# A change to a kernel

A Trainium2 kernel in Tile for eight cores. Each change is traced through the code before it is run; then its result is given, and at the end why.

## The inputs

From the reference program:

~~~python
kernel_name = 'mk_adaln_d1_jaxref_r8_3c0ce7'
~~~

The reference program's inputs, by name, type and shape, before any split over the cores:

~~~text
L0_attn_hidden_states: bfloat16 [1, 2048, 256]
L0_attn_in_proj_w: bfloat16 [1024, 256]
L0_attn_conv_w: bfloat16 [512, 1, 4]
L0_attn_conv_b: bfloat16 [512]
L0_attn_x_proj_w: bfloat16 [160, 512]
L0_attn_dt_proj_w: bfloat16 [512, 128]
L0_attn_dt_proj_b: bfloat16 [512]
L0_attn_A_log: bfloat16 [512, 16]
L0_attn_D: bfloat16 [512]
L0_attn_out_proj_w: bfloat16 [256, 512]
L0_ffn_gate_w: bfloat16 [64, 256]
L0_ffn_gu_w: bfloat16 [64, 128, 256]
L0_ffn_dp_w: bfloat16 [64, 256, 64]
L0_ffn_sh_gate_w: bfloat16 [64, 256]
L0_ffn_sh_up_w: bfloat16 [64, 256]
L0_ffn_sh_down_w: bfloat16 [256, 64]
L0_ffn_sh_gate1_w: bfloat16 [1, 256]
L0_c: bfloat16 [1, 256]
L0_wmod: bfloat16 [256, 1536]
~~~

## The kernel

This version passes the check below. Lines that stand in the diff are not repeated here, as marked.

~~~python
import concourse.bass as bass
from concourse import mybir
from contextlib import ExitStack
F = mybir.ActivationFunctionType
A = mybir.AluOpType
AX = mybir.AxisListType
f32 = mybir.dt.float32
bf = mybir.dt.bfloat16
hf = mybir.dt.float16
# ... lines 10 to 19 stand in the diff
        "L0_ffn_gu_w": (X, None, None),
        "L0_ffn_dp_w": (X, None, None),
        "L0_attn_A_log": (X, None),
        "L0_attn_D": (X,),
    }
def kernel(tc, ins, outs):
    nc = tc.nc
    out = outs[0]
    v, s, g_, pe = nc.vector, nc.scalar, nc.gpsimd, nc.tensor
    x_in = ins["L0_attn_hidden_states"]
    pid = nc.partition_id()
    with ExitStack() as st:
        cst = st.enter_context(tc.sbuf_pool(name="cst", bufs=1))
        dram = st.enter_context(tc.tile_pool(name="dram", bufs=1, space=bass.MemoryType.DRAM))
        frx = ExitStack()
        fr = frx.enter_context(tc.sbuf_pool(name="fr", bufs=1))
        def T(shape, dt, name):
# ... lines 37 to 43 stand in the diff
        Bb = T([128, 8, 256], hf, "Bb")
        Cb = T([128, 8, 256], hf, "Cb")
# ... lines 46 to 52 stand in the diff
        xh = FT([4, 256], bf, "xh")
        nc.sync.dma_start(out=xh[:], in_=x_in[0, bass.ds((pid * 256 + 2044) % 2048, 4), :])
        c_t = FT([128, 2], bf, "c_t")
        nc.scalar.dma_start(out=c_t[:], in_=ins["L0_c"][:, :].rearrange("o (k p) -> p (o k)", p=128))
        wmod = FT([128, 2, 1536], bf, "wmod")
        wmv = ins["L0_wmod"][:, :].rearrange("(k p) m -> p k m", p=128)
        nc.scalar.dma_start(out=wmod[:, :, 0:512], in_=wmv[:, :, 0:512])
        ipw = FT([128, 2, 4, 256], bf, "ipw")
        nc.sync.dma_start(out=ipw[:], in_=ins["L0_attn_in_proj_w"][:, :].rearrange("(t p m) h -> p t m h", t=2, m=4))
        xw = ins["L0_attn_x_proj_w"]
        xpw = FT([128, 512], bf, "xpw")
        nc.sync.dma_start(out=xpw[:], in_=xw[0:128, :])
        xpb = FT([32, 512], bf, "xpb")
        nc.sync.dma_start(out=xpb[:], in_=xw[128:160, :])
        dpw = FT([128, 4, 128], bf, "dpw")
        nc.sync.dma_start(out=dpw[:], in_=ins["L0_attn_dt_proj_w"][:, :].rearrange("(p m) r -> p m r", m=4))
        nc.sync.dma_start(out=wmod[:, :, 512:1536], in_=wmv[:, :, 512:1536])
        gun = FT([128, 4, 2, 256], bf, "gun")
        guv = ins["L0_ffn_gu_w"][:, :, :].rearrange("(p e) (t i) h -> t e i p h", e=2, t=2)
        for t in range(2):
            for e in range(2):
                nc.sync.dma_start(out=gun[64 * e:64 * e + 64, :, t, :], in_=guv[t, e])
        dpn = FT([128, 2, 8, 64], bf, "dpn")
        for m in range(2):
            nc.sync.dma_start(out=dpn[:, m], in_=ins["L0_ffn_dp_w"][:, 128 * m:128 * m + 128, :].rearrange("e p i -> p e i"))
        opw = FT([128, 2, 512], bf, "opw")
        nc.sync.dma_start(out=opw[:], in_=ins["L0_attn_out_proj_w"][:, :].rearrange("(m p) c -> p m c", p=128))
        xb = T([128, 3, 256], bf, "xb")
        xv = x_in[0, :, :].rearrange("(c r j) f -> r j c f", c=4, r=8)
        for h in range(2):
            nc.sync.dma_start(out=xb[64 * h:64 * h + 64, 0:1, :], in_=xv[bass.ds(pid, 1), :, h:h + 1, :].squeeze(0))
            nc.sync.dma_start(out=xb[64 * h:64 * h + 64, 1:3, :], in_=xv[bass.ds(pid, 1), :, 2:4, :].squeeze(0))
        idf = T([128, 128], f32, "idf")
        g_.memset(idf[:], 0.0)
        mhalf = T([128, 4], f32, "mhalf")
        g_.memset(mhalf[:], -0.5)
# ... lines 89 to 109 stand in the diff
        s.activation(dum[:], mhalf[:, 0:1], F.Silu)
        idb = T([128, 128], bf, "idb")
# ... lines 112 to 117 stand in the diff
            sm = sems.pop(0)
            inc = cc.remote_dma_broadcast_einops(dst, src, remote_sem=sm, **kw)
            cc.wait_inc(sm, inc, acquire=[dst])
        PAT = "R (S a) b c -> S (a b) R c"
        AG = "R p f -> S p R f"
        fps = ExitStack()
        pp = fps.enter_context(tc.psum_pool(name="ps0", bufs=1))
        ppt = fps.enter_context(tc.psum_pool(name="pst", bufs=2))
        ppf = fps.enter_context(tc.psum_pool(name="psf", bufs=4))
        def trans(srcs, idn=idb):
            p = ppt.tile([128, 1024], bf, name="ptr")
            o = 0
            for a, M, K in srcs:
                pe.transpose(p[0:M, o:o + K], a, idn[0:K, 0:K])
                o += K
            return p
# ... lines 134 to 141 stand in the diff
        v.bn_stats(st6[0:4, 2, :], xh[:])
# ... lines 143 to 165 stand in the diff
            pm = pp.tile([128, 8, 3], f32, name="pm")
            for m in range(lo, hi):
# ... lines 168 to 200 stand in the diff
        for h in range(2):
            p = fp()
            for mm in range(2):
                m = 2 * h + mm
                for k in range(2):
                    pe.matmul(p[:, 256 * mm:256 * mm + 256], ipT[:, 1, k, 128 * m:128 * m + 128], hT[:, k, 4:260], start=(k == 0), stop=(k == 1))
# ... lines 207 to 236 stand in the diff
            pe.matmul(px[:, 0:256], xpT[:, k, :], us[:, k, :], start=(k == 0), stop=(k == 3))
        dtr = FT([128, 256], hf, "dtr")
        v.tensor_copy(dtr[:], px[:, 0:256])
        pbc = fp()
        Bl = FT([128, 256], hf, "Bl")
        Cl = FT([128, 256], hf, "Cl")
        for q in range(2):
            for k in range(4):
                pe.matmul(pbc[:, 256 * q:256 * q + 256], xbT[:, k, 128 * q:128 * q + 128], us[:, k, :], start=(k == 0), stop=(k == 3))
        for h in range(2):
            p = fp()
            for mm in range(2):
                m = 2 * h + mm
                pe.matmul(p[:, 256 * mm:256 * mm + 256], dtbv[:, m, :], on1b[:], start=True, stop=False)
                pe.matmul(p[:, 256 * mm:256 * mm + 256], dtT[:, 128 * m:128 * m + 128], dtr[:], start=False, stop=True)
            s.activation(dt[:, 2 * h:2 * h + 2, :].rearrange("p m t -> p (m t)"), p[:], F.Softplus)
        v.tensor_scalar(Bl[:], pbc[:, 0:256], 1.0 / 32.0, None, A.mult)
        xch(Bb[:], Bl[:], repeat=AG)
        xch(dt_r[:], dt[:], rearrange=PAT)
# ... lines 256 to 276 stand in the diff
        mn = FT([128, 16], f32, "mn")
        v.tensor_reduce(mn[:], idf[:].rearrange("p (d n) -> p n d", n=16), axis=AX.X, op=A.add)
        stk = T([128, 64], f32, "stk")
        v.tensor_tensor(stk[:], idf[:, 0:64], idf[:, 64:128], A.add)
        alh = FT([64, 16], hf, "alh")
        v.tensor_copy(alh[:], al[:])
        pA = pp.tile([128, 8, 16], f32, name="pm")
        for g in range(8):
            pe.matmul(pA[:, g, :], sel[:, 128 * g:128 * g + 128], alh[:], start=True, stop=True)
        am = FT([128, 8, 16], f32, "am")
        v.tensor_tensor(am[:], pA[:], mn[:].unsqueeze(1).broadcast_to([128, 8, 16]), A.mult)
        alc = FT([128, 8], f32, "alc")
        v.tensor_reduce(alc[:], am[:], axis=AX.X, op=A.add)
        ae = FT([128, 8], f32, "ae")
        s.activation(ae[:], alc[:], F.Exp)
        Acol = T([128, 8], f32, "Acol")
        v.tensor_scalar(Acol[:], ae[:], -1.0, None, A.mult)
        dDf = FT([64, 1], f32, "dDf")
# ... lines 295 to 300 stand in the diff
        gab = []
        for i, q in enumerate((2, 5)):
            t1 = FT([128, 2], f32, "gt1%d" % i)
            t2 = FT([128, 2], f32, "gt2%d" % i)
            gg = T([128, 2], f32, "gg%d" % i)
            v.scalar_tensor_tensor(t1[:], mod[:, q, :], -1.0, mod[:, q, :], A.mult, A.max)
            v.tensor_scalar(t2[:], mod[:, q, :], 0.0, 2.0, A.is_ge, A.mult)
            v.tensor_scalar(t1[:], t1[:], 0.25, None, A.max)
            v.scalar_tensor_tensor(gg[:], t2[:], -1.0, t1[:], A.add, A.mult)
            gab.append(gg)
        ga, gb = gab
# ... lines 312 to 322 stand in the diff
        woT = T([64, 8, 256], bf, "woT")
        for h in range(2):
            p = trans([(og[:, m, 64 * R:64 * R + 64], 64, 128) for R in range(4 * h, 4 * h + 4) for m in range(2)])
            (s.copy if h else v.tensor_copy)(woT[:, 4 * h:4 * h + 4, :].rearrange("p r h -> p (r h)"), p[0:64, :])
        gwT = T([128, 2, 65], f32, "gwT")
        shT = T([128, 2, 128], bf, "shT")
        p = ppt.tile([128, 1024], bf, name="ptr")
        for k in range(2):
            pe.transpose(p[:, 66 * k:66 * k + 65], gwn[:, 128 * k:128 * k + 128], idb[0:65, 0:65])
            pe.transpose(p[:, 256 + 128 * k:384 + 128 * k], shn[:, 128 * k:128 * k + 128], idb[:])
        for k in range(2):
            s.copy(gwT[:, k, :], p[:, 66 * k:66 * k + 65])
        s.copy(shT[:].rearrange("p k m -> p (k m)"), p[:, 256:512])
        sdg = FT([128, 2, 64], bf, "sdg")
        for m in range(2):
            v.tensor_scalar(sdg[:, m, :], sdn[:, m, :], gb[:, m:m + 1], None, A.mult)
        sdT = T([64, 256], bf, "sdT")
        p = trans([(sdg[:, m, :], 64, 128) for m in range(2)])
        s.copy(sdT[:], p[0:64, 0:256])
        fps.close()
        Bf = Bb[:].rearrange("p r t -> p (r t)")
        Cf = Cb[:].rearrange("p r t -> p (r t)")
        dtf = dt_r[:].rearrange("p r t -> p (r t)")
        usf = us_r[:].rearrange("p r t -> p (r t)")
        sgf = sg_r[:].rearrange("p r t -> p (r t)")
        frx.close()
        sx = ExitStack()
        sp = st.enter_context(tc.sbuf_pool(name="sc", bufs=3))
        ap_ = st.enter_context(tc.sbuf_pool(name="ap", bufs=LA + 1))
        bp = st.enter_context(tc.sbuf_pool(name="bp", bufs=4))
        hp = st.enter_context(tc.sbuf_pool(name="hp", bufs=10))
        dtep = st.enter_context(tc.sbuf_pool(name="dtep", bufs=2))
        mo = st.enter_context(tc.sbuf_pool(name="mo", bufs=1))
        mo2 = st.enter_context(tc.sbuf_pool(name="mo2", bufs=2))
        ppm = st.enter_context(tc.psum_pool(name="psm", bufs=1))
        ppg = st.enter_context(tc.psum_pool(name="psg", bufs=3))
        ppd = st.enter_context(tc.psum_pool(name="psd", bufs=2))
# ... lines 360 to 368 stand in the diff
            dte[c] = t
        def exp_u(i):
            c, g = divmod(i, 8)
            pd = ppd.tile([128, CH], f32, name="pd")
            pe.matmul(pd[:], sel[:, 128 * g:128 * g + 128], dtf[:, c * CH:(c + 1) * CH], start=True, stop=True)
            aq[i] = ap_.tile([128, CH], f32, name="a")
            s.activation(aq[i][:], pd[:], F.Exp, scale=Acol[:, g:g + 1])
        def b_u(i):
            c, g = divmod(i, 8)
            bq[i] = bp.tile([128, CH], hf, name="b")
            g_.tensor_tensor(bq[i][:], dte[c][:, g, :], Bf[:, c * CH:(c + 1) * CH], A.mult)
# ... lines 380 to 397 stand in the diff
            for R in range(8):
                for h in range(2):
# ... lines 400 to 409 stand in the diff
            g_.tensor_tensor(r[:], ve[:], mhalf[:, 0:1], A.pow)
            yield
            xn2 = mo.tile([128, 256], f32, name="xn2")
            v.tensor_scalar(xn2[:], x1[:], m2[:, 0:1], r[:], A.subtract, A.mult)
            pt = ppm.tile([128, 2, 128], f32, name="po")
            for k in range(2):
                pe.transpose(pt[:, k, :], xn2[:, 128 * k:128 * k + 128], idf[:])
            h2f = mo.tile([128, 2, 128], f32, name="h2f")
            h2 = mo2.tile([128, 2, 128], hf, name="h2")
            for k in range(2):
                s.activation(h2f[:, k, :], pt[:, k, :], F.Identity, bias=mod[:, 3, k:k + 1], scale=cb1[:, k:k + 1])
            g_.tensor_copy(h2[:], h2f[:])
            yield
            pl = ppm.tile([128, 65], f32, name="po")
            for k in range(2):
# ... lines 425 to 434 stand in the diff
            s.activation(th[:], pl[:, 64:65], F.Tanh, scale=0.5)
            ex = mo.tile([128, 64], f32, name="ex")
            s.activation(ex[:], pl[:, 0:64], F.Exp, bias=nm[:])
            yield
# ... lines 439 to 449 stand in the diff
            else:
                for h in range(2):
                    hs = slice(64 * h, 64 * h + 64)
                    v.tensor_scalar(W2[hs, :, 0:4, :], em[hs, 32 * h:32 * h + 32].rearrange("t (r p e) -> t p r e", p=4, e=2), ri[hs, :], wsc, A.mult, A.mult)
            yield
            nq = 8 if big else 4
            def gu(q, t):
                pg = ppg.tile([128, 512], f32, name="pg")
                p_, r0_ = (q // 2, 4 * (q % 2)) if big else (q, 0)
# ... lines 459 to 468 stand in the diff
                pe.matmul(psh[:], h2[:, k, :], shT[:, k, :], start=(k == 0), stop=(k == 1))
            S = mo2.tile([128, 8, 512], hf, name="S")
            ssh = mo.tile([128, 64], hf, name="ssh")
            if silu:
                s.activation(ssh[:], psh[:, 0:64], F.Silu)
            else:
                s.activation(ssh[:], psh[:, 0:64], F.Tanh, scale=0.5)
            ush = mo.tile([128, 64], hf, name="ush")
            s.copy(ush[:], psh[:, 64:128])
            if not silu:
                gsh = mo.tile([128, 64], hf, name="gsh")
                v.scalar_tensor_tensor(gsh[:], ssh[:], 1.0, psh[:, 0:64], A.add, A.mult)
                ssh = gsh
            tsh = mo.tile([128, 64], bf, name="tsh")
            if silu:
                for q in range(nq):
# ... lines 485 to 491 stand in the diff
            tshT = mo.tile([64, 128], bf, name="tshT")
            s.copy(tshT[:], pst[:])
            pout = ppm.tile([128, 256], f32, name="pout")
            pe.matmul(pout[0:128 if big else 64, :], tshT[:, 0:128 if big else 64], sdT[:], start=True, stop=False)
            yield
            pend = []
            def down(q, tT):
# ... lines 499 to 508 stand in the diff
                v.tensor_tensor(t2[:], sw[:], u16[:], A.mult)
                pt2 = ppg.tile([128, 4, 128], bf, name="pg")
# ... lines 511 to 517 stand in the diff
                if q < nq:
                    if silu:
                        sq = S[:, q, :]
                    else:
                        pg = gu(q, 0)
                        tq = mo2.tile([128, 512], hf, name="tq")
                        s.activation(tq[:], pg[:], F.Tanh, scale=0.5)
                        s_ = mo2.tile([128, 512], hf, name="s_")
                        v.scalar_tensor_tensor(s_[:], tq[:], 1.0, pg[:], A.add, A.mult)
                        sq = s_[:]
                    pu = gu(q, 1)
                    u16 = mo2.tile([128, 512], hf, name="u16")
                    s.copy(u16[:], pu[:])
                    Wq = (W2[:, q // 2, 4 * (q % 2):4 * (q % 2) + 4, :] if big else W2[:, q, 0:4, :]).rearrange("p r e -> p (r e)")
                    sw = mo2.tile([128, 512], hf, name="sw")
                    g_.tensor_tensor(sw[:].rearrange("p (e i) -> p e i", i=64), sq.rearrange("p (e i) -> p e i", i=64),
                                     Wq.unsqueeze(2).broadcast_to([128, 8, 64]), A.mult)
                nd = None
                if m_ is not None:
                    nd = (m_[0], mid(*m_))
                if d_ is not None:
                    down(*d_)
                d_ = nd
                m_ = (q, sw, u16) if q < nq else None
                yield
            ob = mo2.tile([128, 256], bf, name="ob")
            if big:
                v.tensor_tensor(ob[:], pout[:], x1[:], A.add)
                src = ob[:]
            else:
                of = mo.tile([128, 256], f32, name="of")
                v.scalar_tensor_tensor(of[:], x1[:], 0.5, pout[:], A.mult, A.add)
                pf = ppm.tile([64, 256], f32, name="po")
                pe.matmul(pf[:], stk[:], of[:], start=True, stop=True)
                v.tensor_copy(ob[0:64, :], pf[:])
                src = ob[0:64, :]
            xch(o_r[b][:], src, repeat=AG)
            if big:
                for h in range(2):
# ... lines 557 to 586 stand in the diff
~~~

## The check

Each version is built for the chip and then run in the instruction-level simulator with its race detector on. The run must end, and the outputs must be finite and agree with the reference within bounds. A version can fail by a data race, a semaphore race, a deadlock, NaN or inf, wrong values, a read of memory that it has not written, or a refusal by the build. The simulator fills memory that was never written with NaN and refuses most reads of bytes that still belong to an earlier tile. Tile gives a tile its slot at its first write; tiles of one tag take their slots in the order in which the code first writes them, while other ready work may be reordered; a deadlock over slots is found when the kernel is built. The race detector takes semaphore waits and drains, with what follows from them, as order. Queue order serves between TensorE's matmuls and transposes, except in the row-tile case below; on another engine it does not order a compute instruction's write after an earlier compute instruction's read, whatever the distance. It also counts as data races, when nothing orders them, two engines on one PSUM bank and 32-partition quadrant, reads included; two matmuls from different row tiles of one tiling mode into one bank and quadrant; and two Pool instructions in which different Q7 cores both read or both write the same 16 partitions, the cores being counted from each operand's start partition. A wait on an engine's compute instruction covers its earlier compute instructions. Most reads of SBUF or PSUM bytes last written under another tensor's name are refused, padding included.

## Change 1, to the kernel above

~~~diff
--- before.py
+++ after.py
@@ -10,10 +10,10 @@
 NCH = 4
 CH = 512
 YS = 1024.0
-LA = 7
-WX = {1: 0, 3: 1, 5: 2, 7: 3}
-PLAN = {18: [0], 19: [0], 20: [0], 21: [0, 0], 22: [0], 23: [0], 24: [0], 25: [0], 26: [0, 1], 27: [0, 1], 28: [0, 1], 29: [0, 1], 30: [0], 31: [0]}
-TAIL = [0, 0, 0, 0, 0, 0, 1, 1, 1, 2, 1, 2, 1, 2, 1, 2]
+LA = 8
+PLAN = {18.5: [0], 19: [0], 19.5: [0], 20: [0], 20.5: [0], 21: [0], 22: [0], 22.5: [0], 23: [0], 23.5: [0], 24: [0], 24.5: [0],
+        25: [0], 25.5: [0], 26: [0], 26.5: [0], 27: [0], 27.5: [0], 28: [0], 29: [0], 30: [0], 30.5: [1], 31: [0], 31.5: [1], 32: [0, 1], 32.5: [1]}
+TAIL = [0, 0, 0, 0, 0, 0] + [1] * 12 + [2, 1] * 6
 def input_shard_spec():
     X = ("core_a", "core_b", "hbm")
     return {
@@ -37,7 +37,8 @@
             return cst.tile(shape, dt, name=name)
         def FT(shape, dt, name):
             return fr.tile(shape, dt, name=name)
-        wall = [T([128, 8, 768], bf, "wall%d" % p) for p in range(4)]
+        wgu = [T([128, 8, 2, 512], bf, "wgu%d" % p) for p in range(2)]
+        wdn = T([128, 8, 4, 256], bf, "wdn")
         dt_r = T([64, 8, 256], hf, "dt_r")
         us_r = T([64, 8, 256], hf, "us_r")
         sg_r = T([64, 8, 256], hf, "sg_r")
@@ -46,7 +47,7 @@
         y_r = [T([64, 8, 64], hf, "y_r%d" % c) for c in range(NCH)]
         NB = [128, 64, 64]
         o_r = [dram.tile([NB[b], 8, 256], bf, name="o_r%d" % b) for b in range(3)]
-        sh_outs = [w[:] for w in wall] + [dt_r[:], us_r[:], sg_r[:], Bb[:], Cb[:]] + [y[:] for y in y_r] + [o[:] for o in o_r]
+        sh_outs = [w[:] for w in wgu] + [wdn[:], dt_r[:], us_r[:], sg_r[:], Bb[:], Cb[:]] + [y[:] for y in y_r] + [o[:] for o in o_r]
         st.enter_context(tc.manual_schedule())
         xt = FT([128, 2, 256], bf, "xt")
         nc.sync.dma_start(out=xt[:], in_=x_in[0, bass.ds(pid * 256, 256), :].rearrange("(i p) h -> p i h", p=128))
@@ -89,21 +90,6 @@
         g_.affine_select(out=idf[:], in_=idf[:], compare_op=A.not_equal, fill=1.0, base=0, pattern=[[-1, 128]], channel_multiplier=1)
         cw = FT([128, 4, 4], bf, "cw")
         g_.dma_start(out=cw[:], in_=ins["L0_attn_conv_w"][:, 0, :].rearrange("(p m) k -> p m k", m=4))
-        cbr = FT([1, 512], bf, "cbr")
-        g_.dma_start(out=cbr[:], in_=ins["L0_attn_conv_b"][:].unsqueeze(0))
-        dtbr = FT([1, 512], bf, "dtbr")
-        g_.dma_start(out=dtbr[:], in_=ins["L0_attn_dt_proj_b"][:].unsqueeze(0))
-        msk = T([128, 8], f32, "msk")
-        g_.memset(msk[:, 0:1], 0.0)
-        g_.memset(msk[:, 1:8], 1.0)
-        mv = FT([128, 3, 2], f32, "mv")
-        g_.memset(mv[:], 1.0)
-        on1 = T([64, 1024], hf, "on1")
-        g_.memset(on1[:], 1.0)
-        on1b = FT([1, 256], bf, "on1b")
-        g_.memset(on1b[:], 1.0)
-        zr = T([128, 120], bf, "zr")
-        g_.memset(zr[:], 0.0)
         wz = FT([128, 512], bf, "wz")
         v.memset(wz[:], 0.0)
         dum = FT([128, 1], f32, "dum")
@@ -112,6 +98,26 @@
         v.tensor_copy(idb[:], idf[:])
         idh = T([128, 128], hf, "idh")
         v.tensor_copy(idh[:], idf[:])
+        cbr = FT([1, 512], bf, "cbr")
+        g_.dma_start(out=cbr[:], in_=ins["L0_attn_conv_b"][:].unsqueeze(0))
+        dtbr = FT([1, 512], bf, "dtbr")
+        g_.dma_start(out=dtbr[:], in_=ins["L0_attn_dt_proj_b"][:].unsqueeze(0))
+        selbc = FT([32, 256], bf, "selbc")
+        g_.tensor_copy(selbc[:].rearrange("k (q d n) -> k q d n", q=2, d=8),
+                       idb[0:32, 0:32].rearrange("k (q n) -> k q n", q=2).unsqueeze(2).broadcast_to([32, 2, 8, 16]))
+        msk = T([128, 8], f32, "msk")
+        g_.memset(msk[:, 0:1], 0.0)
+        g_.memset(msk[:, 1:8], 1.0)
+        mv = FT([128, 3, 2], f32, "mv")
+        g_.memset(mv[:], 1.0)
+        on1 = T([64, 1], hf, "on1")
+        g_.memset(on1[:], 1.0)
+        on1b = FT([1, 256], bf, "on1b")
+        g_.memset(on1b[:], 1.0)
+        zr = T([128, 120], bf, "zr")
+        g_.memset(zr[:], 0.0)
+        al = FT([64, 16], bf, "al")
+        g_.dma_start(out=al[:], in_=ins["L0_attn_A_log"][:, :])
         cc = st.enter_context(tc.collective(replica_groups=[list(range(8))], shared_outs=sh_outs, sems=16))
         sems = list(cc.sems)
         def xch(dst, src, **kw):
@@ -134,8 +140,10 @@
         def fp():
             return ppf.tile([128, 512], f32, name="pf")
         pw0 = fp()
-        for i in range(8):
-            pe.matmul(pw0[:], wz[:, 0:128], wz[:], start=True, stop=True)
+        def warm(n):
+            for i in range(n):
+                pe.matmul(pw0[:], wz[:, 0:128], wz[:], start=True, stop=True)
+        warm(16)
         st6 = FT([128, 3, 6], f32, "st6")
         for i in range(2):
             v.bn_stats(st6[:, i, :], xt[:, i, :])
@@ -143,23 +151,36 @@
         for i in range(2):
             v.bn_aggr(mv[:, i, :], st6[:, i, :])
         v.bn_aggr(mv[0:4, 2, :], st6[0:4, 2, :])
-        ve = FT([128, 3], f32, "ve")
-        v.tensor_scalar(ve[:], mv[:, :, 1], 1e-5, None, A.add)
-        rs = FT([128, 3], f32, "rs")
-        g_.tensor_tensor(rs[:], ve[:], mhalf[:, 0:3], A.pow)
-        cdg = FT([128, 4, 4, 128], bf, "cdg")
-        g_.affine_select(out=cdg[:].rearrange("p m k c -> p (m k) c"), in_=cw[:].rearrange("p m k -> p (m k)").unsqueeze(2).broadcast_to([128, 16, 128]),
-                         compare_op=A.is_equal, fill=0.0, base=0, pattern=[[0, 16], [-1, 128]], channel_multiplier=1)
         scf = FT([128, 2], f32, "scf")
         s.activation(scf[:], c_t[:], F.Silu)
         sc3 = FT([128, 2, 3], bf, "sc3")
         r1 = FT([128, 2], f32, "r1")
         r2 = FT([128, 2], f32, "r2")
+        ve = FT([128, 3], f32, "ve")
         v.tensor_copy(sc3[:, :, 0], scf[:])
+        v.tensor_scalar(ve[:], mv[:, :, 1], 1e-5, None, A.add)
+        rs = FT([128, 3], f32, "rs")
+        g_.tensor_tensor(rs[:], ve[:], mhalf[:, 0:3], A.pow)
         v.tensor_tensor(r1[:], scf[:], sc3[:, :, 0], A.subtract)
         v.tensor_copy(sc3[:, :, 1], r1[:])
         v.tensor_tensor(r2[:], r1[:], sc3[:, :, 1], A.subtract)
         v.tensor_copy(sc3[:, :, 2], r2[:])
+        cdg = FT([128, 4, 4, 128], bf, "cdg")
+        g_.affine_select(out=cdg[:].rearrange("p m k c -> p (m k) c"), in_=cw[:].rearrange("p m k -> p (m k)").unsqueeze(2).broadcast_to([128, 16, 128]),
+                         compare_op=A.is_equal, fill=0.0, base=0, pattern=[[0, 16], [-1, 128]], channel_multiplier=1)
+        sel = T([64, 1024], hf, "sel")
+        g_.affine_select(out=sel[:].rearrange("k (m n) -> k m n", n=16), in_=on1[:].unsqueeze(2).broadcast_to([64, 64, 16]),
+                         compare_op=A.is_equal, fill=0.0, base=0, pattern=[[-1, 64], [0, 16]], channel_multiplier=1)
+        dD = FT([64, 1], bf, "dD")
+        g_.dma_start(out=dD[:], in_=ins["L0_attn_D"][:].unsqueeze(1))
+        gwn = FT([65, 256], bf, "gwn")
+        g_.dma_start(out=gwn[0:64, :], in_=ins["L0_ffn_gate_w"][:, :])
+        g_.dma_start(out=gwn[64:65, :], in_=ins["L0_ffn_sh_gate1_w"][:, :])
+        shn = FT([128, 256], bf, "shn")
+        g_.dma_start(out=shn[0:64, :], in_=ins["L0_ffn_sh_gate_w"][:, :])
+        g_.dma_start(out=shn[64:128, :], in_=ins["L0_ffn_sh_up_w"][:, :])
+        sdn = FT([128, 2, 64], bf, "sdn")
+        g_.dma_start(out=sdn[:], in_=ins["L0_ffn_sh_down_w"][:, :].rearrange("(m p) i -> p m i", p=128))
         mod = T([128, 6, 2], f32, "mod")
         modf = mod[:].rearrange("p a b -> p (a b)")
         def mods(lo, hi):
@@ -168,33 +189,59 @@
                 for k in range(2):
                     pe.matmul(pm[:, m - lo, :], wmod[:, k, 128 * m:128 * m + 128], sc3[:, k, :], start=(k == 0), stop=(k == 1))
             v.tensor_reduce(modf[:, lo:hi], pm[:, 0:hi - lo, :], axis=AX.X, op=A.add)
+        ipT = FT([128, 2, 2, 512], bf, "ipT")
+        pi = [trans([(ipw[:, t, m, 128 * k:128 * k + 128], 128, 128) for k in range(2) for m in range(4)]) for t in range(2)]
+        s.copy(ipT[:, 0].rearrange("p k m -> p (k m)"), pi[0][:])
+        xn = FT([128, 2, 256], hf, "xn")
+        xnh = FT([4, 256], hf, "xnh")
+        for i in range(2):
+            v.tensor_scalar(xn[:, i, :], xt[:, i, :], mv[:, i, 0:1], rs[:, i:i + 1], A.subtract, A.mult)
         mods(0, 4)
         ca1 = FT([128, 2], f32, "ca1")
         v.tensor_scalar(ca1[:], mod[:, 1, :], 1.0, None, A.add)
-        ipT = FT([128, 2, 2, 512], bf, "ipT")
-        pi = [trans([(ipw[:, t, m, 128 * k:128 * k + 128], 128, 128) for k in range(2) for m in range(4)]) for t in range(2)]
-        xn = FT([128, 2, 256], hf, "xn")
-        xnh = FT([4, 256], hf, "xnh")
         v.tensor_scalar(xnh[:], xh[:], mv[0:4, 2, 0:1], rs[0:4, 2:3], A.subtract, A.mult)
-        for i in range(2):
-            v.tensor_scalar(xn[:, i, :], xt[:, i, :], mv[:, i, 0:1], rs[:, i:i + 1], A.subtract, A.mult)
-        s.copy(ipT[:, 1].rearrange("p k m -> p (k m)"), pi[1][:])
-        v.tensor_copy(ipT[:, 0].rearrange("p k m -> p (k m)"), pi[0][:])
-        pT = pp.tile([128, 2, 260], hf, name="pT")
+        pT = pp.tile([128, 2, 264], hf, name="pT")
         hT = FT([128, 2, 260], hf, "hT")
         for k in range(2):
-            pe.transpose(pT[:, k, 0:4], xnh[:, 128 * k:128 * k + 128], idh[0:4, 0:4])
             for i in range(2):
                 pe.transpose(pT[:, k, 4 + 128 * i:132 + 128 * i], xn[:, i, 128 * k:128 * k + 128], idh[:])
-        v.tensor_scalar(hT[:, 0, :], pT[:, 0, :], ca1[:, 0:1], mod[:, 0, 0:1], A.mult, A.add)
-        s.activation(hT[:, 1, :], pT[:, 1, :], F.Identity, bias=mod[:, 0, 1:2], scale=ca1[:, 1:2])
-        v.tensor_scalar(hT[:, :, 0:4], hT[:, :, 0:4], msk[:, bass.ds(pid, 1)], None, A.mult)
+        for k in range(2):
+            pe.transpose(pT[:, k, 260:264], xnh[:, 128 * k:128 * k + 128], idh[0:4, 0:4])
+        for k in range(2):
+            v.tensor_scalar(hT[:, k, 4:260], pT[:, k, 4:260], ca1[:, k:k + 1], mod[:, 0, k:k + 1], A.mult, A.add)
+        hh = FT([128, 2, 4], f32, "hh")
+        for k in range(2):
+            v.tensor_scalar(hh[:, k, :], pT[:, k, 260:264], ca1[:, k:k + 1], mod[:, 0, k:k + 1], A.mult, A.add)
+        v.tensor_scalar(hT[:, :, 0:4], hh[:], msk[:, bass.ds(pid, 1)], None, A.mult)
+        s.copy(ipT[:, 1].rearrange("p k m -> p (k m)"), pi[1][:])
+        xpv = xpw[:].rearrange("r (p m) -> r m p", m=4)
+        xbv = xpb[:].rearrange("r (p m) -> r m p", m=4)
+        xpT = FT([128, 4, 128], bf, "xpT")
+        xbT = FT([128, 4, 256], bf, "xbT")
+        dtT = FT([128, 512], bf, "dtT")
+        px_ = trans([(xpv[:, m, :], 128, 128) for m in range(4)] + [(dpw[:, m, :], 128, 128) for m in range(4)])
+        warm(10)
+        pbs = []
+        for h in range(2):
+            pb = fp()
+            for m in (2 * h, 2 * h + 1):
+                pe.matmul(pb[:, 256 * (m % 2):256 * (m % 2) + 256], xbv[:, m, :], selbc[:], start=True, stop=True)
+            v.tensor_copy(xbT[:, 2 * h:2 * h + 2, :].rearrange("p a b -> p (a b)"), pb[:])
         uu = FT([128, 4, 260], hf, "uu")
         for m in range(4):
             p = fp()
             for k in range(2):
-                pe.matmul(p[:, 0:259], ipT[:, 0, k, 128 * m:128 * m + 128], hT[:, k, 1:260], start=(k == 0), stop=(k == 1))
-            (s.copy if m % 2 else v.tensor_copy)(uu[:, m, 0:259], p[:, 0:259])
+                pe.matmul(p[:, 0:256], ipT[:, 0, k, 128 * m:128 * m + 128], hT[:, k, 4:260], start=(k == 0), stop=(k == 1))
+            for k in range(2):
+                pe.matmul(p[:, 256:260], ipT[:, 0, k, 128 * m:128 * m + 128], hT[:, k, 0:4], start=(k == 0), stop=(k == 1))
+            if m % 2:
+                s.copy(uu[:, m, 4:260], p[:, 0:256])
+                s.copy(uu[:, m, 0:4], p[:, 256:260])
+            else:
+                v.tensor_copy(uu[:, m, 4:260], p[:, 0:256])
+                v.tensor_copy(uu[:, m, 0:4], p[:, 256:260])
+        v.tensor_copy(xpT[:].rearrange("p a b -> p (a b)"), px_[:, 0:512])
+        v.tensor_copy(dtT[:], px_[:, 512:1024])
         us = FT([128, 4, 256], hf, "us")
         sg = FT([128, 4, 256], hf, "sg")
         dt = FT([128, 4, 256], hf, "dt")
@@ -207,30 +254,14 @@
             s.activation(sg[:, 2 * h:2 * h + 2, :].rearrange("p m t -> p (m t)"), p[:], F.Silu)
         cbv = cbr[:].rearrange("o (p m) -> o m p", m=4)
         dtbv = dtbr[:].rearrange("o (p m) -> o m p", m=4)
-        selbc = FT([32, 256], bf, "selbc")
-        g_.tensor_copy(selbc[:].rearrange("k (q d n) -> k q d n", q=2, d=8),
-                       idb[0:32, 0:32].rearrange("k (q n) -> k q n", q=2).unsqueeze(2).broadcast_to([32, 2, 8, 16]))
-        xpv = xpw[:].rearrange("r (p m) -> r m p", m=4)
-        xbv = xpb[:].rearrange("r (p m) -> r m p", m=4)
-        xpT = FT([128, 4, 128], bf, "xpT")
-        xbT = FT([128, 4, 256], bf, "xbT")
-        dtT = FT([128, 512], bf, "dtT")
-        p = trans([(xpv[:, m, :], 128, 128) for m in range(4)] + [(dpw[:, m, :], 128, 128) for m in range(4)])
-        v.tensor_copy(xpT[:].rearrange("p a b -> p (a b)"), p[:, 0:512])
-        v.tensor_copy(dtT[:], p[:, 512:1024])
         for h in range(2):
             p = fp()
             for mm in range(2):
                 m = 2 * h + mm
                 pe.matmul(p[:, 256 * mm:256 * mm + 256], cbv[:, m, :], on1b[:], start=True, stop=False)
                 for k in range(4):
-                    pe.matmul(p[:, 256 * mm:256 * mm + 256], cdg[:, m, k, :], uu[:, m, k:k + 256], start=False, stop=(k == 3))
+                    pe.matmul(p[:, 256 * mm:256 * mm + 256], cdg[:, m, k, :], uu[:, m, k + 1:k + 257], start=False, stop=(k == 3))
             s.activation(us[:, 2 * h:2 * h + 2, :].rearrange("p m t -> p (m t)"), p[:], F.Silu)
-        for h in range(2):
-            pb = fp()
-            for m in (2 * h, 2 * h + 1):
-                pe.matmul(pb[:, 256 * (m % 2):256 * (m % 2) + 256], xbv[:, m, :], selbc[:], start=True, stop=True)
-            v.tensor_copy(xbT[:, 2 * h:2 * h + 2, :].rearrange("p a b -> p (a b)"), pb[:])
         xch(us_r[:], us[:], rearrange=PAT)
         px = fp()
         for k in range(4):
@@ -256,21 +287,6 @@
         v.tensor_scalar(Cl[:], pbc[:, 256:512], 1.0 / 32.0, None, A.mult)
         xch(Cb[:], Cl[:], repeat=AG)
         xch(sg_r[:], sg[:], rearrange=PAT)
-        al = FT([64, 16], bf, "al")
-        g_.dma_start(out=al[:], in_=ins["L0_attn_A_log"][:, :])
-        dD = FT([64, 1], bf, "dD")
-        g_.dma_start(out=dD[:], in_=ins["L0_attn_D"][:].unsqueeze(1))
-        gwn = FT([65, 256], bf, "gwn")
-        g_.dma_start(out=gwn[0:64, :], in_=ins["L0_ffn_gate_w"][:, :])
-        g_.dma_start(out=gwn[64:65, :], in_=ins["L0_ffn_sh_gate1_w"][:, :])
-        shn = FT([128, 256], bf, "shn")
-        g_.dma_start(out=shn[0:64, :], in_=ins["L0_ffn_sh_gate_w"][:, :])
-        g_.dma_start(out=shn[64:128, :], in_=ins["L0_ffn_sh_up_w"][:, :])
-        sdn = FT([128, 2, 64], bf, "sdn")
-        g_.dma_start(out=sdn[:], in_=ins["L0_ffn_sh_down_w"][:, :].rearrange("(m p) i -> p m i", p=128))
-        sel = T([64, 1024], hf, "sel")
-        g_.affine_select(out=sel[:].rearrange("k (m n) -> k m n", n=16), in_=on1[:].rearrange("k (m n) -> k m n", n=16),
-                         compare_op=A.is_equal, fill=0.0, base=0, pattern=[[-1, 64], [0, 16]], channel_multiplier=1)
         r0 = FT([128, 8], f32, "r0")
         v.tensor_reduce(r0[:], idf[:].rearrange("p (d n) -> p d n", n=16), axis=AX.X, op=A.add)
         v.tensor_copy(zr[:, 56:64], r0[:])
@@ -295,6 +311,10 @@
         v.tensor_copy(dDf[:], dD[:])
         dgD = T([64, 64], bf, "dgD")
         v.tensor_scalar(dgD[:], idb[0:64, 0:64], dDf[:], 1.0 / YS, A.mult, A.mult)
+        ogu = [T([128, 2, 512], bf, "ogu%d" % h) for h in range(2)]
+        for h in range(2):
+            p = trans([(gun[:, 2 * h + p_, t, 128 * k:128 * k + 128], 128, 128) for p_ in range(2) for t in range(2) for k in range(2)])
+            (s.copy if h else v.tensor_copy)(ogu[h][:].rearrange("p a b -> p (a b)"), p[:])
         mods(4, 12)
         cb1 = T([128, 2], f32, "cb1")
         v.tensor_scalar(cb1[:], mod[:, 4, :], 1.0, None, A.add)
@@ -312,11 +332,9 @@
         dpg = FT([128, 2, 512], bf, "dpg")
         for m in range(2):
             v.tensor_scalar(dpg[:, m, :], dpn[:, m].rearrange("p e i -> p (e i)"), gb[:, m:m + 1], None, A.mult)
-        own = [T([128, 768], bf, "own%d" % p) for p in range(4)]
-        for p_ in range(4):
-            p = trans([(gun[:, p_, t, 128 * k:128 * k + 128], 128, 128) for t in range(2) for k in range(2)]
-                      + [(dpg[:, m, 128 * p_:128 * p_ + 128], 128, 128) for m in range(2)])
-            (s.copy if p_ % 2 else v.tensor_copy)(own[p_][:], p[:, 0:768])
+        odn = T([128, 4, 256], bf, "odn")
+        p = trans([(dpg[:, m, 128 * p_:128 * p_ + 128], 128, 128) for p_ in range(4) for m in range(2)])
+        s.copy(odn[:].rearrange("p a b -> p (a b)"), p[:])
         og = FT([128, 2, 512], bf, "og")
         for m in range(2):
             v.tensor_scalar(og[:, m, :], opw[:, m, :], ga[:, m:m + 1], None, A.mult)
@@ -360,9 +378,10 @@
         ppy = st.enter_context(tc.psum_pool(name="psy", bufs=1))
         dtu_r = cst.tile([64, 2048], hf, name="dtu_r")
         dte, aq, bq, hq, py = {}, {}, {}, {}, {}
+        def mul_dtu(t0, t1):
+            v.tensor_tensor(dtu_r[:, t0:t1], dtf[:, t0:t1], usf[:, t0:t1], A.mult)
         def load_dte(c):
             t0 = c * CH
-            v.tensor_tensor(dtu_r[:, t0:t0 + CH], dtf[:, t0:t0 + CH], usf[:, t0:t0 + CH], A.mult)
             t = dtep.tile([128, 8, CH], hf, name="dte")
             for g in range(8):
                 nc.sync.dma_start(out=t[:, g, :], in_=dtu_r[8 * g:8 * g + 8, t0:t0 + CH].unsqueeze(1).broadcast_to([8, 16, CH]))
@@ -380,18 +399,21 @@
         def sc_u(i):
             c, g = divmod(i, 8)
             t0, t1 = c * CH, (c + 1) * CH
+            hq[i] = hp.tile([128, CH], hf, name="h")
+            v.tensor_tensor_scan(hq[i][:], aq.pop(i)[:], bq.pop(i)[:], 0.0 if c == 0 else hq[i - 8][:, CH - 1:CH], A.mult, A.add)
+        def c_u(i):
+            c, g = divmod(i, 8)
+            t0, t1 = c * CH, (c + 1) * CH
             if g == 0:
                 py[c] = ppy.tile([64, CH], f32, name="py")
                 pe.matmul(py[c][:], dgD[:], usf[:, t0:t1], start=True, stop=False)
-            hq[i] = hp.tile([128, CH], hf, name="h")
-            v.tensor_tensor_scan(hq[i][:], aq.pop(i)[:], bq.pop(i)[:], 0.0 if c == 0 else hq[i - 8][:, CH - 1:CH], A.mult, A.add)
             hc = sp.tile([128, CH], hf, name="hc")
             v.tensor_tensor(hc[:], hq[i][:], Cf[:, t0:t1], A.mult)
             pe.matmul(py[c][:], zr[:, 56 - 8 * g:120 - 8 * g], hc[:], start=False, stop=(g == 7))
-            if g == 7:
-                yg = mo2.tile([64, CH], hf, name="yg")
-                v.tensor_tensor(yg[:], py[c][:], sgf[:, t0:t1], A.mult)
-                xch(y_r[c][:], yg[:], rearrange="R p (S j) -> S p R j")
+        def y_u(c):
+            yg = mo2.tile([64, CH], hf, name="yg")
+            v.tensor_tensor(yg[:], py[c][:], sgf[:, c * CH:(c + 1) * CH], A.mult)
+            xch(y_r[c][:], yg[:], rearrange="R p (S j) -> S p R j")
         def back(b, silu):
             big = b == 0
             po = ppm.tile([128, 256], f32, name="po")
@@ -400,10 +422,13 @@
                     pe.matmul(po[64 * h:64 * h + 64, :], y_r[h if big else b + 1][:, R, :], woT[:, R, :], start=(R == 0), stop=(R == 7))
             x1 = mo2.tile([128, 256], f32, name="x1")
             v.scalar_tensor_tensor(x1[:], po[:], YS, xb[:, b, :], A.mult, A.add)
+            yield
             s6 = mo.tile([128, 6], f32, name="s6")
             v.bn_stats(s6[:], x1[:])
+            yield
             m2 = mo.tile([128, 2], f32, name="m2")
             v.bn_aggr(m2[:], s6[:])
+            yield
             ve = mo.tile([128, 1], f32, name="ve2")
             v.tensor_scalar(ve[:], m2[:, 1:2], 1e-5, None, A.add)
             r = mo.tile([128, 1], f32, name="r2_")
@@ -425,10 +450,12 @@
                 pe.matmul(pl[:], h2f[:, k, :], gwT[:, k, :], start=(k == 0), stop=(k == 1))
             m8 = mo.tile([128, 8], f32, name="m8")
             v.max(m8[:], pl[:, 0:64])
+            yield
             nm = mo.tile([128, 1], f32, name="nm")
             v.tensor_scalar(nm[:], m8[:, 0:1], -1.0, None, A.mult)
             rp = mo.tile([128, 64], f32, name="rp")
             v.match_replace(rp[:], m8[:], pl[:, 0:64], -3.0e38)
+            yield
             mk = mo.tile([128, 64], f32, name="mk")
             v.tensor_tensor(mk[:], rp[:], pl[:, 0:64], A.not_equal)
             th = mo.tile([128, 1], f32, name="th")
@@ -439,11 +466,13 @@
             em = mo.tile([128, 64], f32, name="em")
             sm = mo.tile([128, 1], f32, name="sm")
             v.scalar_tensor_tensor(em[:], ex[:], 1.0, mk[:], A.mult, A.mult, accum_out=sm[:])
+            yield
             ri = mo.tile([128, 1], f32, name="ri")
             v.reciprocal(ri[:], sm[:])
             wsc = 1.0 if silu else 0.5
             sgt = mo2.tile([128, 1], f32, name="sgt")
             v.tensor_scalar(sgt[:], th[:], 1.0, 0.5 * wsc, A.add, A.mult)
+            yield
             W2 = mo2.tile([128, 4, 8, 2], hf, name="W2")
             if big:
                 v.tensor_scalar(W2[:], em[:].rearrange("t (r p e) -> t p r e", p=4, e=2), ri[:], wsc, A.mult, A.mult)
@@ -459,10 +488,10 @@
                 for k in range(2):
                     o = 256 * t + 128 * k
                     if big:
-                        pe.matmul(pg[:], h2[:, k, :], wall[p_][:, r0_:r0_ + 4, o:o + 128], start=(k == 0), stop=(k == 1))
+                        pe.matmul(pg[:], h2[:, k, :], wgu[p_ // 2][:, r0_:r0_ + 4, p_ % 2, o:o + 128], start=(k == 0), stop=(k == 1))
                     else:
                         for h in range(2):
-                            pe.matmul(pg[64 * h:64 * h + 64, :], h2[:, k, 64 * h:64 * h + 64], wall[p_][:, 4 * h:4 * h + 4, o:o + 128], start=(k == 0), stop=(k == 1))
+                            pe.matmul(pg[64 * h:64 * h + 64, :], h2[:, k, 64 * h:64 * h + 64], wgu[p_ // 2][:, 4 * h:4 * h + 4, p_ % 2, o:o + 128], start=(k == 0), stop=(k == 1))
                 return pg
             psh = ppm.tile([128, 128], f32, name="po")
             for k in range(2):
@@ -485,7 +514,7 @@
                     pg = gu(q, 0)
                     s.activation(S[:, q, :], pg[:], F.Silu)
                     if q % 2:
-                        yield
+                        yield "silu"
             v.scalar_tensor_tensor(tsh[:], ush[:], sgt[:], ssh[:], A.mult, A.mult)
             pst = ppm.tile([64, 128], bf, name="po")
             pe.transpose(pst[:], tsh[:], idb[:])
@@ -499,10 +528,10 @@
                 p_, r0_ = (q // 2, 4 * (q % 2)) if big else (q, 0)
                 for r_ in range(4):
                     if big:
-                        pe.matmul(pout[:], tT[:, r_, :], wall[p_][:, r0_ + r_, 512:768], start=False, stop=(q == nq - 1 and r_ == 3))
+                        pe.matmul(pout[:], tT[:, r_, :], wdn[:, r0_ + r_, p_, :], start=False, stop=(q == nq - 1 and r_ == 3))
                     else:
                         for h in range(2):
-                            pe.matmul(pout[64 * h:64 * h + 64, :], tT[:, r_, 64 * h:64 * h + 64], wall[p_][:, 4 * h + r_, 512:768],
+                            pe.matmul(pout[64 * h:64 * h + 64, :], tT[:, r_, 64 * h:64 * h + 64], wdn[:, 4 * h + r_, p_, :],
                                       start=(h == 1 and q == 0 and r_ == 0), stop=(q == nq - 1 and r_ == 3))
             def mid(q, sw, u16):
                 t2 = mo2.tile([128, 512], bf, name="t2")
@@ -511,7 +540,7 @@
                 for r_ in range(4):
                     pe.transpose(pt2[:, r_, :], t2[:, 128 * r_:128 * r_ + 128], idb[:])
                 tT = mo2.tile([128, 4, 128], bf, name="tT")
-                (v.tensor_copy if not silu or q % 4 == 3 else s.copy)(tT[:], pt2[:])
+                (v.tensor_copy if not silu or q % 2 else s.copy)(tT[:], pt2[:])
                 return tT
             m_, d_ = None, None
             for q in range(nq + 2):
@@ -557,30 +586,44 @@
                     nc.sync.dma_start(out=out[0, 512 * h:512 * h + 512, :].rearrange("(r j) f -> j r f", r=8), in_=o_r[b][64 * h:64 * h + 64])
             else:
                 nc.sync.dma_start(out=out[0, 512 + 512 * b:1024 + 512 * b, :].rearrange("(r j) f -> j r f", r=8), in_=o_r[b][:])
+        mul_dtu(0, CH)
         load_dte(0)
+        mul_dtu(CH, 4 * CH)
+        load_dte(1)
         ne = nb = 0
         gens = {}
-        for i in range(32):
-            while ne < min(32, i + LA):
+        hold = False
+        def step(b):
+            if b not in gens:
+                gens[b] = back(b, b == 0)
+            return next(gens[b], None) == "silu"
+        for i in range(33):
+            while ne < min(32, i + LA) and not hold:
                 exp_u(ne)
                 ne += 1
             while nb < min(32, i + 2):
                 b_u(nb)
                 nb += 1
-            sc_u(i)
-            if i in WX:
-                p_ = WX[i]
-                xch(wall[p_][:], own[p_][:], repeat=AG)
-            if i % 8 == 2 and i < 24:
+            if i < 32:
+                sc_u(i)
+            for b in PLAN.get(i, ()):
+                hold = step(b)
+            if i:
+                c_u(i - 1)
+                if i % 8 == 0:
+                    y_u(i // 8 - 1)
+            if i == 1:
+                xch(wgu[0][:].rearrange("p r a b -> p r (a b)"), ogu[0][:].rearrange("p a b -> p (a b)"), repeat=AG)
+            elif i == 3:
+                xch(wgu[1][:].rearrange("p r a b -> p r (a b)"), ogu[1][:].rearrange("p a b -> p (a b)"), repeat=AG)
+            elif i == 9:
+                xch(wdn[:].rearrange("p r a b -> p r (a b)"), odn[:].rearrange("p a b -> p (a b)"), repeat=AG)
+            if i in (8, 16):
                 load_dte(i // 8 + 1)
-            for b in PLAN.get(i, ()):
-                if b not in gens:
-                    gens[b] = back(b, b == 0)
-                next(gens[b], None)
+            for b in PLAN.get(i + 0.5, ()):
+                hold = step(b)
         for b in TAIL:
-            if b not in gens:
-                gens[b] = back(b, b == 0)
-            next(gens[b], None)
+            step(b)
         for b in range(3):
             for _ in gens[b]:
                 pass
~~~

### Trace

1. Hunks in order.
- Constants: `LA` 7→8, so `ap` takes 9 bufs; `WX` goes; `PLAN` gains half keys; `TAIL` has 30 entries.
- `wall` becomes `wgu` (two) plus `wdn`; `sh_outs` follows.
- Setup: Pool tiles move below `idb`; `on1` shrinks to [64,1]; `selbc` and `al` move up.
- `warm` is added; `ve`/`rs` move down below `scf`, and `sel` and the gate loads move up.
- `ipT`, `pT` [128,2,264], `hh`, `px_`, `xbT` and `uu` are reordered, with new halo columns.
- `own` becomes `ogu` and `odn`.
- `sc_u` splits into `sc_u`, `c_u`, `y_u`; `load_dte` loses its multiply.
- `back` gains yields, new weight indices and another engine choice in `mid`.
- The main loop has 33 trips with `step` and `hold`.

2. Pool setup. Does `selbc` read `idb` before it is written? `v.tensor_copy(idb[:], idf[:])` stands above it. The new `sel` reads `on1[:].unsqueeze(2).broadcast_to([64, 64, 16])`, both free dims broadcast from the one written column. The test is k − m = 0 over 64 m and 16 n, which gives the same matrix. `mv` is still memset before `bn_aggr`, and `msk`, `zr`, `on1b` before their uses. The Pool compute operands start at partition 0, so core k keeps its own 16 partitions.

3. `ptr` slots (2). `pi[0]` and `pi[1]` fill both. `s.copy(ipT[:, 0]...)` frees the first and `s.copy(ipT[:, 1]...)` the second, both above `px_ = trans(...)`. `px_` is read by two vector copies before the next `trans`, in `ogu`. No tile waits on a later reader.

4. `pf` slots (4). `pw0` has slot 0 and is written again by `warm(10)`. Before that no other `fp()` is called; afterwards pb0, pb1 and uu m=0 take slots 1 to 3, and m=1 takes slot 0 after the last warm matmul. The banks are `pm`, `pT`, two `ptr`, four `pf`: 8. `pT` is 2·264·2 = 1056 B, one bank.

5. Is any of `pT` read unwritten? Columns 0:4 are not written, but the reads are `4:260` and `260:264`, both covered by transposes (4..131, 132..259, 260..263). The Trainium skill's PSUM page says a 2-byte transpose writes slot pairs as aligned words. Starts 4, 132 and 260, plus 264 for k=1, are all even and the counts are even, so each element lands at its address. `hT[:, :, 0:4]` comes from `hh` times the mask, and `hT[:, k, 4:260]` from the main part, so all 260 columns are filled.

6. The `uu` bank holds two groups: `p[:, 0:256]` for k=0,1, then `p[:, 256:260]`, whose start clears the bank's bits. The same page says bits are cleared and not data; the first group has already ended, so its sums stand. All four matmuls precede the copies in code, and Tile serialises different engines on one bank. Each p is read by one engine. Indices: the old `uu[j]` was hT[j+1] with the tap at k; the new `uu[j]` is hT[j] with the tap at k+1. For k=3 the range is 4:260, in bounds. The values match.

7. Weights. `ogu[h]` orders p_, t, k: 8·128 = 1024 columns, so p_%2 selects 512 and `o = 256*t + 128*k` selects the block. `wgu[p_ // 2][:, r0_:r0_ + 4, p_ % 2, o:o + 128]` agrees. `odn` orders p_ then m, 256 per p_, and `wdn[:, r, p_, :]` agrees. `odn` stands after `gb`, which scales `dpg`. The exchanged views are [128,8,1024] from [128,1024], the same rank as the old 768 case.
Semaphores: 5 activations + 3 weights + 4 `y_r` + 3 `o_r` = 15 pops from 16.

8. Scan loop. Trip 0: exp 0..7 and b 0,1; scan 0. Trip 1: exp 8, scan 1, then `c_u(0)`. Live `a` tiles at the head are at most 8 of 9, with the previous one released by its scan. `h` tile i reuses tile i−10, whose readers are scan i−2 and `c_u(i-10)` in trip i−9, both earlier. At i=8, scan 8 reads hq[0], `c_u(7)` closes py[0], and `y_u(0)` reads it before `c_u(8)` in trip 9 takes the single `py` slot. At i=32 only `c_u(31)` and `y_u(3)` run.

9. `dte` (2 bufs). Chunks 0 and 1 load first, with `mul_dtu(CH, 4 * CH)` written before load 1. Load 2 at i=8 reuses chunk 0, whose `b_u` 0..7 were issued by trip 6. Load 3 at i=16 reuses chunk 1, issued by trip 14. `b_u(16)` comes at trip 14 and `b_u(24)` at 22, both after their loads.

10. Can `hold` starve `aq.pop(i)`? Generator 0 yields 11 times before the silu loop. Its steps run 18.5, 19, 19.5, 20, 20.5, 21, 22, 22.5, 23, 23.5, 24 (eleventh), then 24.5 returns "silu". The head of trip 24 has already issued exps to min(32, 32) = 32. The hold therefore stops nothing needed; it clears at 26.5.

11. Generators and single slots. Generator 0 starts after `y_u(1)` (trip 16). It has 26 yields and so ends at step 27; PLAN gives 23 and the six zeros finish it. Generator 1 starts at 30.5, after `y_u(2)` (trip 24), and takes 4 steps, none of them touching `pout` or `pg`. Its `pout` at step 12 follows generator 0's last read. Generator 2 starts in TAIL after `y_u(3)`, beside steps 17 to 19 of generator 1. There `po` alternates, each use read within its own step; `pf` is read before generator 2's `pt` takes the slot in its step 5. `pl`, which lives over steps 6 to 8, meets no other `po` user: generator 1 is finished by then. `x1` for generator 2 reuses generator 0's slot, already read. In `mo`, `th`, `em` and `ri` span yields while only one generator is in that phase.
The wdn exchange is at trip 9, long before the first `down`.

12. Legality and space. `mid` may copy PSUM bf16 to SBUF on either engine. The weight tiles keep 49152 B in total; `ap` grows 2048 B and `on1` shrinks by about as much, so no space sum is needed. `hT` k=1 moves from ScalarE to VectorE, altering only rounding before fp16.

13. Weighing: no fault was found on any path. The riskiest new accesses are the halo columns, closed by `v.tensor_scalar(hT[:, :, 0:4], hh[:], ...)`, and the possible exp stall, closed by all 32 exps being out at the head of trip 24. What remains is the collective helper's acceptance of rearranged views and one unused semaphore, for which no printed line gives a reason to refuse. The forecast is a pass.

Verdict before the run: it passes the check (chance of passing: 85 in 100).

### Result

The version passed the check.

## Why change 1 passed

A near version deadlocked:

~~~text
concourse.bass_interp.DeadlockException: Deadlock detected!
Tile py_780 (needed by I-781, InstMatmult from kernel.py::404) is waiting for a slot of tag 'py' (without tag= or offset=, a tile's tag is its name) of pool 'psy' (bufs=1); all of that tag's slots are held by py_689.
Tile dte_896 (needed by I-897, InstDMACopy from kernel.py::387) is waiting for a slot of tag 'dte' (without tag= or offset=, a tile's tag is its name) of pool 'dtep' (bufs=2); all of that tag's slots are held by dte_644, dte_791.
If the tiles on a line above must be live at the same time, raise bufs= for their tag or give some of them another tag.
[cut]
~~~

From that version to this one:

~~~diff
--- before.py
+++ after.py
@@ -400,7 +400,4 @@
             c, g = divmod(i, 8)
             t0, t1 = c * CH, (c + 1) * CH
-            if g == 0:
-                py[c] = ppy.tile([64, CH], f32, name="py")
-                pe.matmul(py[c][:], dgD[:], usf[:, t0:t1], start=True, stop=False)
             hq[i] = hp.tile([128, CH], hf, name="h")
             v.tensor_tensor_scan(hq[i][:], aq.pop(i)[:], bq.pop(i)[:], 0.0 if c == 0 else hq[i - 8][:, CH - 1:CH], A.mult, A.add)
@@ -408,4 +405,7 @@
             c, g = divmod(i, 8)
             t0, t1 = c * CH, (c + 1) * CH
+            if g == 0:
+                py[c] = ppy.tile([64, CH], f32, name="py")
+                pe.matmul(py[c][:], dgD[:], usf[:, t0:t1], start=True, stop=False)
             hc = sp.tile([128, CH], hf, name="hc")
             v.tensor_tensor(hc[:], hq[i][:], Cf[:, t0:t1], A.mult)
~~~

The place that could most easily have broken is the single `py` slot (`psy`, `bufs=1`), because the consumer now runs one trip behind the scan. In trip 8 the code calls `sc_u(8)`, then `c_u(7)`, then `y_u(0)`.

This version opens a chunk's accumulator inside `c_u`, under `if g == 0:`. `py[1]` is therefore first written by `c_u(8)` in trip 9, after `c_u(7)` has issued py[0]'s last matmul and `y_u(0)` has read it.

The near version opened it in `sc_u`. There `sc_u(8)` makes py[1] and issues its `dgD` matmul while py[0] still lacks `c_u(7)`'s matmul and `y_u(0)`'s read, both written later. The message says this: `py_780`, needed by InstMatmult I-781, waits for the only slot, held by `py_689`. With that matmul ahead on TensorE, the release cannot come; that `c_u(7)`'s matmul is not moved in front of it fits `tc.manual_schedule()` and the message, though no printed rule states it.

The `dte_896` line is likely a consequence: its two slots stay held because chunks behind the blocked step never finish. Tile found this at build, so no program reaches a chip.

The deciding rule has two parts: from the stated Tile facts, in agreement with the message, a slot is taken at first write, in code order; and under `tc.manual_schedule()` a matmul that waits for its slot holds the matmuls written after it on TensorE. The kernel before the change also opened `py` in `sc_u`, but there the last matmul and the `yg` read stood in the same function, so `sc_u(7)` finished with py[0] before `sc_u(8)`.

The trace in hindsight. The forecast was right. Step 8 decided it: `y_u(0)` reads py[0] "before `c_u(8)` in trip 9 takes the single `py` slot", which is exactly the order the near version breaks.

Step 9 is false in "`b_u(16)` comes at trip 14 and `b_u(24)` at 22". The bound `i + 2` gives trips 15 and 23; its conclusion stands, since the loads are at trips 8 and 16. Step 8's "only" for i=32 holds for the scan functions alone: `PLAN` also steps generators 0 and 1 at 32 and generator 1 at 32.5, as step 11 counts.

The pass settles, for the build and simulator, step 13's doubts about the rearranged collective views and the unused sixteenth semaphore. No step rested on left-out lines.

To carry over. When a loop body is split so that consumption lags production by a trip, check that each single-slot accumulator is first written after the previous one's last write and read in code order, not in the earlier half.
